# A change to a kernel

A Trainium2 kernel in raw Bass. Each change is traced through the code before it is run; then its result is given, and at the end why.

## The inputs

From the reference program:

~~~python
kernel_name = 'mk_adaln_d1_jaxref_r8_8c77eb'
~~~

The reference program's inputs, by name, type and shape:

~~~text
L0_attn_x: float32 [4, 512, 128]
L0_attn_Wd_q_w: float32 [128, 64]
L0_attn_Wd_q_b: float32 [64]
L0_attn_Wu_q_w: float32 [64, 128]
L0_attn_Wu_q_b: float32 [128]
L0_attn_Wq_r_w: float32 [64, 128]
L0_attn_Wq_r_b: float32 [128]
L0_attn_Wk_r_w: float32 [128, 128]
L0_attn_Wk_r_b: float32 [128]
L0_attn_Wd_kv_w: float32 [128, 64]
L0_attn_Wd_kv_b: float32 [64]
L0_attn_Wu_k_w: float32 [64, 128]
L0_attn_Wu_k_b: float32 [128]
L0_attn_Wu_v_w: float32 [64, 128]
L0_attn_Wu_v_b: float32 [128]
L0_attn_Wo_w: float32 [128, 128]
L0_attn_Wo_b: float32 [128]
L0_ffn_Wqkv: float32 [6, 128, 3072]
L0_ffn_q_scale: float32 [6, 64]
L0_ffn_k_scale: float32 [6, 64]
L0_ffn_Wo: float32 [6, 1024, 128]
L0_ffn_ln_g: float32 [6, 128]
L0_ffn_ln_b: float32 [6, 128]
L0_ffn_W1: float32 [6, 128, 682]
L0_ffn_b1: float32 [6, 682]
L0_ffn_W2: float32 [6, 341, 128]
L0_ffn_b2: float32 [6, 128]
L0_c: float32 [4, 128]
L0_wmod: float32 [128, 768]
~~~

## The kernel

This version passes the check below. Parts that the changes do not touch are left out, as marked.

~~~python
import itertools
from contextlib import ExitStack
import numpy as np
import concourse.bass as bass
from concourse import mybir
F32 = mybir.dt.float32
F32R = mybir.dt.float32r
BF16 = mybir.dt.bfloat16
ALU = mybir.AluOpType
ACT = mybir.ActivationFunctionType
AX_X = mybir.AxisListType.X
AX_XY = mybir.AxisListType.XY
P = 128
B, T, D = 4, 512, 128
TT = T // P
AH, AD = 16, 8
AQ = 64
AG = 4
NG = AH // AG
DEPTH, H, DH, WIN = 6, 16, 64, 32
INNER = H * DH
HP = H // 2
NWIN = T // WIN
DI = int(D * 4 * 2 / 3)
DI_CHUNKS = [(c, min(P, DI - c)) for c in range(0, DI, P)]
NC = len(DI_CHUNKS)
EPS = 1e-5
NEG = -1e30
GT = 4
WCH = INNER // 2
NRAW, NSWAP, NSQ = 4, 4, 4
SC = 32
HU = H // 2
MU = HU // 2
UT = 2 * MU
LT = 2 * B * UT
LB = 2 * B * TT
NT = DEPTH * LT
NB = DEPTH * LB
LAG = GT + 4
BATCH = 2 * TT
VEC = {}
# ... lines 43 to 50 left out
NVEC = len(VEC)
class Once:
    def __init__(self, engine):
        self.engine, self.passed = engine, {}
    def wait_ge(self, sem, value):
        if value > self.passed.get(sem.name, 0):
            self.passed[sem.name] = value
            self.engine.wait_ge(sem, value)
class Ring:
    def __init__(self, banks, filled, emptied):
        self.banks, self.filled, self.emptied = banks, filled, emptied
        self.turn, self.order, self.by, self.nth, self.counts = {}, [], {}, {}, {}
    def take(self, by, *step):
        self.turn[step] = len(self.order)
        self.order.append(step)
        self.counts[by] = self.nth[step] = self.counts.get(by, 0) + 1
        self.by[step] = by
    def bank(self, *step):
        return self.banks[self.turn[step] % len(self.banks)]
    def fills(self, *step):
        return self.filled
    def empties(self, *step):
        return self.emptied[self.by[step]]
    def full(self, *step):
        return self.filled, self.turn[step] + 1
    def empty(self, *step):
        return self.empties(*step), self.nth[step]
    def free(self, *step):
        k = self.turn[step] - len(self.banks)
        return self.empty(*self.order[k]) if k >= 0 else (self.filled, 0)
def order_a():
    steps = [("mod",)]
# ... lines 83 to 97 left out
    def maxima(b, g):
        for t in range(TT):
            for h in range(g * AG, g * AG + AG):
                steps.append(("maxima", b, h, t))
                yield
    def finish(b):
        for step in (("oT", b), ("proj", b), ("norm2", b)):
            steps.append(step)
            yield
        steps.append(("rT", b))
    for _ in prepare(0):
        pass
    for _ in maxima(0, 0):
# ... lines 111 to 145 left out
        for _ in later:
            pass
        finishing = finish(b)
    for _ in finishing:
        pass
    return steps
def tile(n):
    i, n = divmod(n, LT)
    k, j = divmod(n, UT)
    return i, k // 2, k % 2, j // MU, (k % 2) * MU + j % MU
def where(n):
    i, n = divmod(n, LB)
    k, t = divmod(n, TT)
    return i, k // 2, k % 2, t
FIRST = tuple((0, kind, half) for kind, half in ((0, 0), (1, 0), (0, 1), (1, 1), ("v", 0), ("v", 1), ("w1", 0),
                                                 ("w1", 1)))
def order_b():
    steps = [("split", *FIRST[0]), ("load", *FIRST[2]), ("split", *FIRST[1]), ("load", *FIRST[3])]
    steps += [("load_wo", 0, 0), ("load_wo", 0, 1), ("load_w2", 0), ("shift_parts", 0)]
    side = {}
    def at(n, *step):
        side.setdefault(n, []).append(step)
    for i in range(DEPTH):
# ... lines 169 to 182 left out
        for half in range(2):
# ... lines 184 to 191 left out
            m = n + 1 + 3 + NC + half
            at(m, "load", i + 1, "w1", half)
            at(m + 1, "split", i + 1, "w1", half)
        at(n + 2 + 3 + NC, "load_w2", i + 1)
    def project():
        for n in range(NT + LAG):
            if n % GT == 0 and 1 <= n <= NT:
                steps.append(("square_sums", n // GT - 1))
            if n >= LAG:
                steps.append(("scale", n - LAG))
            if n % GT == 3 and GT < n <= NT + 3:
                steps.append(("norm_parts", n // GT - 1))
            if (n + 1) % (2 * UT) == 0 and n + 1 < NT:
                steps.append(("shift_parts", (n + 1) // (2 * UT)))
            if n < NT:
                steps.append(("heads", n))
            if n % 2 == 0 and 4 <= n < NT + 4:
                steps.append(("rotate", n - 4))
                steps.append(("rotate", n - 3))
            if n % 2 == 1 and n < NT:
                steps.append(("swap", n - 1))
            if n % GT == 1 and GT < n <= NT + 1:
                steps.append(("norms", n // GT - 1))
            if n % GT == 3 and GT < n <= NT + 3:
                steps.append(("norm_rows", n // GT - 1))
            yield
    def aside(n):
        steps.extend(side.pop(n, []))
    def attention():
        steps.append(("values", 0))
        steps.append(("scores", 0))
        steps.append(("sums", 0))
        for n in range(NB):
            yield
            steps.append(("blocks", n))
            steps.append(("move", n))
            if n + 1 < NB:
                steps.append(("scores", n + 1))
            aside(n - 0.5)
            yield
            if n + 1 < NB:
                steps.append(("values", n + 1))
                steps.append(("sums", n + 1))
            if n:
                steps.append(("product", n - 1))
            steps.append(("apply", n))
            aside(n)
        steps.append(("product", NB - 1))
    projecting = project()
    for n in range(2 * UT + 1):
        next(projecting)
        k = 2 + n // 2
        if n % 2 == 0 and k < len(FIRST):
            steps.append(("split", *FIRST[k]))
            if k + 2 < len(FIRST):
                steps.append(("load", *FIRST[k + 2]))
    for _ in attention():
        next(projecting, None)
    for n in sorted(side):
        aside(n)
    return steps
def build(nc, a, out):
    ctx = ExitStack()
    sem = lambda name: ctx.enter_context(nc.semaphore(name))
    def sb(scope, name, shape, dt=F32):
        return scope.enter_context(nc.sbuf_tensor(name, shape, dt))
    psum = ctx.enter_context(nc.psum_tensor("psum", [P, 8, 512], F32))
    bank = lambda i: psum[:, i, :]
    def ring(name, banks):
        return Ring([bank(i) for i in banks], sem(f"s_{name}_filled"),
                    {by: sem(f"s_{name}_emptied_{by}") for by in ("dve", "act")})
    ident = sb(ctx, "ident", [P, P])
    vecs = sb(ctx, "vecs", [P, NVEC])
    xT = sb(ctx, "xT", [P, B, T])
    rT = sb(ctx, "rT", [P, B, T])
    mod = sb(ctx, "mod", [P, 6, B])
    stats = sb(ctx, "stats", [P, TT, 6])
# ... lines 269 to 272 left out
    xn = sb(ctx, "xn", [P, TT, P])
    vec = lambda key, n=P: vecs[0:n, VEC[key]:VEC[key] + 1]
    xn_all = xn[:, :, :].rearrange("p t d -> p (t d)")
    sa = ExitStack()
# ... lines 277 to 322 left out
    wo = sb(ctx, "wo", [P, HP, D])
# ... lines 324 to 328 left out
    raw = sb(ctx, "raw", [P, NRAW, T])
    swapped = sb(ctx, "swapped", [P, NSWAP, T])
# ... lines 331 to 345 left out
    sdiff = sb(ctx, "sdiff", [P, HU, 2 * WIN])
    px = sb(ctx, "px", [P, 2, HU, WIN])
    pt = sb(ctx, "pt", [P, 2, HU, WIN])
    pxT = sb(ctx, "pxT", [P, 2, 2, HU, WIN])
# ... lines 350 to 374 left out
    s_mod = sem("s_mod_op")
    s_stats, s_mv, s_std, s_rstd, s_xn = (sem(f"s_{n}") for n in ("stats", "mv", "std", "rstd", "xn"))
    s_qk = sem("s_qk")
    s_hi = sem("s_hi")
# ... lines 379 to 385 left out
    def before(plan, kind, step):
        return sum(s[0] == kind for s in plan[:plan.index(step)])
    maxima_before = {s: [t for t in plan_a[:plan_a.index(s)] if t[0] == "maxima"][-1] for s in plan_a
                     if s[0] == "spread"}
# ... lines 390 to 397 left out
    for step in plan_b:
        if step[0] in ("values", "apply", "token_major", "feature_major", "gate", "write_out"):
            bank_b.take("act", *step)
        if step[0] in ("product", "up", "down"):
# ... lines 402 to 408 left out
        if step[0] == "split":
            splits.append(step[1:])
    s_cb = sem("s_constants_b_loaded")
    s_wraw = [sem("s_wraw0_loaded"), sem("s_wraw1_loaded")]
    s_wo = [sem("s_wo0_loaded"), sem("s_wo1_loaded")]
    s_w2 = sem("s_w2_loaded")
    s_fill_p, s_fill_d = sem("s_fills_pool"), sem("s_fills_dve")
    s_split_d, s_split_p = sem("s_split_dve"), sem("s_split_pool")
    s_xhi, s_xlo = sem("s_xs_hi"), sem("s_xs_lo")
    s_heads, s_raw, s_sq, s_cos = sem("s_heads"), sem("s_raw"), sem("s_sq"), sem("s_cos")
    s_swap = [sem(f"s_swap{k}") for k in range(NSWAP // 2)]
    s_sin, s_rot = sem("s_sin"), sem("s_rotated")
    s_ssum, s_nsq, s_ln, s_y0 = sem("s_square_sums"), sem("s_nsq"), sem("s_ln"), sem("s_rnorm_guess")
    s_newton, s_parts = sem("s_rnorm_op"), sem("s_rn_parts")
    s_scb, s_smax, s_sdiff, s_px = sem("s_scores"), sem("s_smax"), sem("s_sdiff"), sem("s_px")
    s_sum, s_pn, s_pt, s_pxT = sem("s_prob_sums"), sem("s_pn"), sem("s_pt"), [sem("s_pxT_even"), sem("s_pxT_odd")]
    s_v0z = sem("s_v0_zeros")
    s_v0 = [sem("s_v0_even"), sem("s_v0_odd")]
    s_rd = sem("s_rd")
    s_xs = sem("s_xs")
    s_statsb, s_mvb, s_var, s_rstdb, s_nmr, s_xnb = (sem(f"s_{n}_b") for n in ("stats", "mv", "var", "rstd", "nmr", "xn"))
    s_hn, s_hhi, s_hlo = sem("s_hn"), sem("s_hn_hi"), sem("s_hn_lo")
    s_y = sem("s_y")
    s_out = sem("s_out")
    NFIRST = len(FIRST)
    def split_done(i, kind, half):
        k = splits.index((i, kind, half))
        return (s_split_d, 2 * k + 2) if k < NFIRST else (s_split_p, 2 * (k - NFIRST) + 2)
    def split_begun(i, kind, half):
        s, n = split_done(i, kind, half)
        return s, n - 1
    def raw_loaded(i, kind, half):
        k = loads.index((i, kind, half))
        return s_wraw[k % 2], 16 * (k // 2 + 1)
    def v0_loaded(n):
        return s_v0[n % 2], 16 * sum(1 if m % TT == 0 else 2 for m in range(n % 2, n + 1, 2))
    def last_heads(i, which, half):
        return i * LT + (B - 1) * 2 * UT + half * UT + which * MU + MU - 1
    def last_unit(i, half):
        return i * LB + (B - 1) * BATCH + half * TT + TT - 1
    def scaled_tile(n, j):
        return (n // TT) * UT + MU + j
    def tensor(engine):
        pe = Once(engine)
        def transpose_tiles(into, src):
            for t in range(TT):
                m = engine.transpose(into[:, t * P:(t + 1) * P], src(t), ident[:, :])
            return m
        def mm3(into, lhs, rhs):
            engine.matmul(into, lhs[0], rhs[0], start=True, stop=False)
            engine.matmul(into, lhs[0], rhs[1], start=False, stop=False)
            return engine.matmul(into, lhs[1], rhs[0], start=False, stop=True)
        pe.wait_ge(s_const, 32)
        for step in plan_a:
            kind, *k = step
            if bank_a.turn.get(step) is not None:
                bk, fills = bank_a.bank(*step), bank_a.fills(*step)
            if kind == "mod":
# ... lines 467 to 471 left out
            elif kind == "xT":
                pe.wait_ge(s_x, 48)
                pe.wait_ge(*bank_a.free(*step))
                transpose_tiles(bk, lambda t: x0[:, k[0] * TT + t, :]).then_inc(fills, 1)
            elif kind == "hT":
                pe.wait_ge(s_xn, TT * nth_a["norm", k[0]] + (TT - 1) * before(plan_a, "norm2", ("norm", k[0])))
                pe.wait_ge(*bank_a.free(*step))
                transpose_tiles(bk, lambda t: xn[:, t, :]).then_inc(fills, 1)
            elif kind == "ct":
                b, n = k
# ... lines 482 to 485 left out
            elif kind == "rope":
# ... lines 487 to 491 left out
                pe.wait_ge(*bank_a.free(*step))
                engine.matmul(bk, w, src[:, :], start=True, stop=True).then_inc(fills, 1)
            elif kind == "v":
                pe.wait_ge(*bank_a.free(*step))
# ... lines 496 to 543 left out
            elif kind == "divide":
                b, g = k
                pe.wait_ge(s_sums, nth_a["sums", b, g])
                pe.wait_ge(*bank_a.free(*step))
                transpose_tiles(bk, lambda t: oG[:, t * P:(t + 1) * P]).then_inc(fills, 1)
            elif kind == "oT":
                pe.wait_ge(*bank_a.empty("divide", k[0], NG - 1))
                pe.wait_ge(*bank_a.free(*step))
                transpose_tiles(bk, lambda t: otok[:, t, :, :].rearrange("p h d -> p (h d)")).then_inc(fills, 1)
            elif kind == "proj":
                pe.wait_ge(*bank_a.empty("oT", k[0]))
                pe.wait_ge(*bank_a.free(*step))
                engine.matmul(bk, wo_a[:, :], oT[:, :], start=True, stop=True).then_inc(fills, 1)
            elif kind == "norm2":
                pe.wait_ge(s_x1, k[0] + 1)
                pe.wait_ge(*bank_a.free(*step))
                transpose_tiles(bk, lambda t: xT[:, k[0], t * P:(t + 1) * P]).then_inc(fills, 1)
            elif kind == "rT":
                pe.wait_ge(*bank_a.empty("norm2", k[0]))
                pe.wait_ge(*bank_a.free(*step))
                transpose_tiles(bk, lambda t: xn[:, t, :]).then_inc(fills, 1)
        pe.wait_ge(*end_a)
        pe.wait_ge(s_cb, 64)
        for step in plan_b:
# ... lines 568 to 587 left out
            elif kind == "norms":
# ... lines 589 to 591 left out
                pe.wait_ge(*bank_n.free(*step))
                transpose_tiles(into, lambda t: nsq[:, t * P:(t + 1) * P]).then_inc(bank_n.fills(*step), 1)
            elif kind == "norm_rows":
                g, = k
# ... lines 596 to 608 left out
            elif kind == "scores":
# ... lines 610 to 615 left out
                for j in range(MU):
                    pe.wait_ge(*bank_n.empty("scale", scaled_tile(n, j)))
                    for s_ in range(2):
                        for w_ in range(2):
                            win, m_ = 4 * t + 2 * w_ + s_, half * MU + j
                            last = j == MU - 1 and s_ == 1 and w_ == 1
                            m = engine.matmul(bank(4)[64 * w_:64 * w_ + 64, (j * 2 + s_) * 64:][:, 0:64],
                                              qz[:, m_, win, :, :].rearrange("p h q -> p (h q)"),
                                              kT[:, m_, win * WIN:(win + 2) * WIN], start=False, stop=last,
                                              skip_group_check=True)
                m.then_inc(s_scb, 1)
            elif kind == "values":
                n, = k
                i, b, half, t = where(n)
                pe.wait_ge(*split_done(i, "v", half))
                pe.wait_ge(*bank_b.free(*step))
                mm3(bk, [p_[:, b % 2, WIN + t * P:WIN + (t + 1) * P] for p_ in (xs_hi, xs_lo)],
                    [w_[:, half, :] for w_ in (wv_hi, wv_lo)]).then_inc(fills, 1)
            elif kind == "apply":
                n, = k
                pe.wait_ge(s_pxT[n % 2], 128 * (n // 2 + 1))
                pe.wait_ge(s_v0z, n // TT + 1)
                pe.wait_ge(*v0_loaded(n))
                pe.wait_ge(*bank_b.empty("values", n))
                pe.wait_ge(*bank_b.free(*step))
                for j in range(MU):
                    for s_ in range(2):
                        for hp in range(2):
                            m = engine.matmul(bk[64 * hp:64 * hp + 64, (2 * j + s_) * 64:(2 * j + s_) * 64 + 64],
                                              (v1 if s_ else v0)[:, n % 2, 2 * j + hp, :], pxT[:, hp, :, 2 * j + s_, :],
                                              start=True, stop=True)
                m.then_inc(fills, 1)
            elif kind == "product":
                n, = k
                i, b, half, t = where(n)
                pe.wait_ge(*bank_b.empty("apply", n))
                pe.wait_ge(s_wo[half], 16 * (i + 1))
                pe.wait_ge(*bank_b.free(*step))
                for j in range(MU):
                    m = engine.matmul(bk[:, 0:P], wo[:, half * MU + j, :], onT[:, j, :], start=j == 0, stop=j == MU - 1)
                m.then_inc(fills, 1)
            elif kind == "token_major":
                f, = k
                pe.wait_ge(s_xs, 2 * (f + 1))
                pe.wait_ge(*bank_b.free(*step))
                transpose_tiles(bk, lambda t: xs[:, t * P:(t + 1) * P]).then_inc(fills, 1)
            elif kind == "feature_major":
                f, = k
                pe.wait_ge(s_xnb, f + 1)
                pe.wait_ge(*bank_b.free(*step))
                transpose_tiles(bk, lambda t: xn[:, t, :]).then_inc(fills, 1)
            elif kind in ("gate", "up"):
                f, c = k
                c0, n = DI_CHUNKS[c]
                c0 += DI if kind == "gate" else 0
                pe.wait_ge(s_hlo, f + 1)
                pe.wait_ge(*split_done(f // B, "w1", 0))
                pe.wait_ge(*split_done(f // B, "w1", 1))
                pe.wait_ge(*bank_b.free(*step))
                mm3(bk[0:n, :], (w1_hi[:, c0:c0 + n], w1_lo[:, c0:c0 + n]), (hn_hi[:, :], hn_lo[:, :])).then_inc(fills, 1)
# ... lines 676 to 682 left out
                    m = engine.matmul(bk, w2[0:n, c, :], hid[0:n, c, :], start=c == 0, stop=c == NC - 1)
                m.then_inc(fills, 1)
            elif kind == "write_out":
                b, = k
                pe.wait_ge(s_y, b + 1)
                pe.wait_ge(*bank_b.free(*step))
                transpose_tiles(bk, lambda t: xT[:, b, t * P:(t + 1) * P]).then_inc(fills, 1)
    halves = ((slice(0, 64), 0), (slice(64, P), 1))
    mod_made = (s_mod, 8)
    def last_norm(step):
        norms = [s for s in plan_a[:plan_a.index(step)] if s[0] in ("norm", "norm2")]
        return (("hT" if norms[-1][0] == "norm" else "rT"), norms[-1][1]) if norms else None
    def norms_to(step):
        return sum(s[0] in ("norm", "norm2") for s in plan_a[:plan_a.index(step) + 1])
    def swapped_in(n):
        return s_swap[n // 2 % 2], 64 * (n // 4 + 1)
    def vector(engine):
        dve = Once(engine)
        def normalise(step, src):
            n = norms_to(step)
            if last_norm(step):
                dve.wait_ge(*bank_a.full(*last_norm(step)))
            for t in range(TT):
                engine.bn_stats(stats[:, t, :], src(t)).then_inc(s_stats, 1)
            dve.wait_ge(s_stats, TT * n)
            for t in range(TT):
                engine.bn_aggr(mv[:, t, :], stats[:, t, :]).then_inc(s_mv, 1)
            dve.wait_ge(s_std, n)
            engine.reciprocal(rstd[:, :], rstd[:, :]).then_inc(s_rstd, 1)
            dve.wait_ge(s_rstd, n)
            for t in range(TT):
                m = engine.tensor_scalar(xn[:, t, :], src(t), mv[:, t, 0:1], rstd[:, t:t + 1], ALU.subtract, ALU.mult)
                if t < TT - 1:
                    m.then_inc(s_xn, 1)
            return m
        dve.wait_ge(s_const, 32)
        for step in plan_a:
            kind, *k = step
            if bank_a.turn.get(step) is not None:
                bk, empties = bank_a.bank(*step), bank_a.empties(*step)
            if kind == "mod":
# ... lines 724 to 744 left out
            elif kind == "norm":
                normalise(step, lambda t: x0[:, k[0] * TT + t, :]).then_inc(s_xn, 1)
            elif kind == "rope":
                b, n, j = k
# ... lines 749 to 818 left out
            elif kind == "norm2":
                dve.wait_ge(*bank_a.full(*step))
                normalise(step, lambda t: bk[:, t * P:(t + 1) * P]).then_inc(empties, 1)
        dve.wait_ge(*end_a)
        engine.memset(qz[:, :, :, :, :], 0.0).then_inc(s_fill_d, 1)
        engine.memset(pxT[:, :, :, :, :], 0.0).then_inc(s_fill_d, 1)
        for step in plan_b:
            kind, *k = step
            if step in bank_b.turn:
                bk, empties = bank_b.bank(*step), bank_b.empties(*step)
            if kind == "split":
                if splits.index(step[1:]) < NFIRST:
                    hi_, lo_ = w_parts[k[1]](k[2])
                    w_ = w_raw[:, loads.index(step[1:]) % 2, 0:hi_.shape[1]]
                    dve.wait_ge(*raw_loaded(*k))
                    engine.tensor_copy(hi_, w_).then_inc(s_split_d, 1)
                    dve.wait_ge(*split_begun(*k))
                    engine.tensor_tensor(lo_, w_, hi_.bitcast(F32), ALU.subtract).then_inc(s_split_d, 1)
            elif kind == "shift_parts":
                f, = k
                for j, (rows, late) in enumerate(halves):
                    hi_, lo_ = (w_[rows, f % 2, WIN + late:] for w_ in (xs_hi, xs_lo))
                    dve.wait_ge(s_xhi, 2 * f + j + 1)
                    engine.tensor_tensor(lo_, rT[rows, f % B, 0:T - late], hi_.bitcast(F32), ALU.subtract).then_inc(s_xlo, 1)
            elif kind == "heads":
                n, = k
# ... lines 845 to 860 left out
            elif kind == "scale":
                n, = k
                _, _, half, which, m_ = tile(n)
                slot, nb, r_ = n % (2 * GT), bank_n.bank(*step), n // (2 * UT)
                dve.wait_ge(s_fill_d, 1)
                dve.wait_ge(s_rot, n + 1)
                dve.wait_ge(s_scb, (r_ - 1) * BATCH + half * TT + TT)
                dve.wait_ge(*bank_n.full(*step))
                if which == 0:
                    for hp in range(2):
                        s_ = slice(64 * hp, 64 * hp + 64)
                        m = engine.tensor_tensor(qz[s_, m_, :, hp, :], u[s_, slot, :].rearrange("p (w q) -> p w q", q=WIN),
                                                 nb[s_, :].rearrange("p (w q) -> p w q", q=WIN), ALU.mult)
                    m.then_inc(bank_n.empties(*step), 1)
                else:
                    engine.tensor_tensor(kT[:, m_, WIN:], u[:, slot, :], nb, ALU.mult).then_inc(bank_n.empties(*step), 1)
            elif kind == "scores":
                n, = k
                sv = bank(4).rearrange("p (k j) -> p k j", j=2 * WIN)
                mb = smax[:, :].rearrange("p (k o) -> p k o", o=1).broadcast_to([P, HU, 2 * WIN])
                dve.wait_ge(s_scb, n + 1)
                engine.tensor_reduce(smax[:, :], sv, AX_X, ALU.max).then_inc(s_smax, 1)
                dve.wait_ge(s_smax, n + 1)
                dve.wait_ge(s_px, n)
                engine.tensor_tensor(sdiff[:, :, :], sv, mb, ALU.subtract).then_inc(s_sdiff, 1)
            elif kind == "sums":
                n, = k
                dve.wait_ge(s_px, n + 1)
                engine.tensor_reduce(rd[:, :], px[:, :, :, :].rearrange("p b k j -> p k b j"), AX_XY, ALU.add).then_inc(s_sum, 1)
                dve.wait_ge(s_sum, n + 1)
                engine.reciprocal(rd[:, :], rd[:, :]).then_inc(s_rd, 1)
            elif kind == "blocks":
                n, = k
                if n:
                    dve.wait_ge(s_pxT[(n - 1) % 2], 128 * ((n - 1) // 2 + 1))
                dve.wait_ge(s_pn, n + 1)
                engine.transpose(pt[:, :, :, :].rearrange("p b k q -> p (b k q)"),
                                 px[:, :, :, :].rearrange("p b k q -> p (b k q)")).then_inc(s_pt, 1)
            elif kind == "product":
                n, = k
                i, b, half, t = where(n)
                r_ = rT[:, b, t * P:(t + 1) * P].rearrange("p (w s q) -> p w s q", w=2, s=2)
                if half:
                    dve.wait_ge(*bank_b.empty("product", n - TT))
                dve.wait_ge(*bank_b.full(*step))
                engine.tensor_tensor(r_, bk[:, 0:P].rearrange("p (s w q) -> p w s q", w=2, s=2), r_,
                                     ALU.add).then_inc(empties, 1)
            elif kind == "statistics":
                f, = k
                dve.wait_ge(s_xnb, f)
# ... lines 911 to 935 left out
            elif kind == "write_out":
                b, = k
                dve.wait_ge(*bank_b.empty("down", (DEPTH - 1) * B + b))
                engine.scalar_tensor_tensor(out=xT[:, b, :], in0=rT[:, b, :], scalar=mod[:, 5, b:b + 1], in1=xT[:, b, :],
                                            op0=ALU.mult, op1=ALU.add).then_inc(s_y, 1)
    def scalar(engine):
        act = Once(engine)
        act.wait_ge(s_const, 32)
        for step in plan_a:
# ... lines 945 to 947 left out
            if kind == "mod":
                act.wait_ge(s_x, 48)
                engine.activation(sig[:, :], cT[:, :], ACT.Exp, scale=-1.0).then_inc(s_sig, 1)
            elif kind == "xT":
                act.wait_ge(*bank_a.full(*step))
# ... lines 953 to 1006 left out
        for step in plan_b:
            kind, *k = step
            if step in bank_b.turn:
                bk, empties = bank_b.bank(*step), bank_b.empties(*step)
            if kind == "shift_parts":
# ... lines 1012 to 1015 left out
                if f >= B:
                    act.wait_ge(*bank_b.empty("down", f - B))
                for rows, late in halves:
                    engine.copy(xs_hi[rows, f % 2, WIN + late:], rT[rows, f % B, 0:T - late]).then_inc(s_xhi, 1)
            elif kind == "heads":
                n, = k
                i, _, _, which, _ = tile(n)
                if n >= NRAW:
                    act.wait_ge(*swapped_in(n - NRAW))
                act.wait_ge(s_heads, n + 1)
                engine.mul(raw[:, n % NRAW, :], bank(n % 2), vec(("ks" if which else "qs", i))).then_inc(s_raw, 1)
                act.wait_ge(s_ssum, (n - NSQ) // GT + 1)
                engine.activation(sq[:, n % NSQ, :], bank(n % 2), ACT.Square).then_inc(s_sq, 1)
# ... lines 1029 to 1034 left out
            elif kind == "norms":
                g, = k
                act.wait_ge(*bank_n.empty(*step))
                engine.activation(rn_y, rn_x, ACT.Ln).then_inc(s_ln, 1)
                act.wait_ge(s_ln, g + 1)
                engine.activation(rn_y, rn_y, ACT.Exp, scale=-0.5).then_inc(s_y0, 1)
            elif kind == "norm_rows":
                g, = k
                if g >= 2:
                    act.wait_ge(*bank_n.full("scale", (g - 2) * GT + GT - 1))
                act.wait_ge(*bank_n.full(*step))
                engine.copy(rnT[:, g % 2, :], bank_n.bank(*step)[0:4 * GT, :]).then_inc(bank_n.empties(*step), 1)
            elif kind == "scores":
                n, = k
                act.wait_ge(s_pt, n)
                act.wait_ge(s_sdiff, n + 1)
                engine.activation(px[:, :, :, :].rearrange("p b k j -> p k b j"),
                                  sdiff[:, :, :].rearrange("p k (b j) -> p k b j", b=2), ACT.Exp,
                                  scale=8.0).then_inc(s_px, 1)
            elif kind == "values":
                n, = k
                act.wait_ge(s_fill_p, 8)
                if n:
                    act.wait_ge(*v0_loaded(n - 1))
                if n >= 2:
                    act.wait_ge(*bank_b.full("apply", n - 2))
                act.wait_ge(*bank_b.full(*step))
                engine.copy(v1[:, n % 2, :, :], bk.rearrange("p (h d) -> p h d", d=DH)).then_inc(empties, 1)
            elif kind == "apply":
                n, = k
                if n:
                    act.wait_ge(*bank_b.full("product", n - 1))
                act.wait_ge(*bank_b.full(*step))
                engine.copy(onT[:, :, :].rearrange("p k c -> p (k c)"), bk).then_inc(empties, 1)
            elif kind == "shifted":
# ... lines 1070 to 1074 left out
                engine.copy(xs[64:P, 0:1], zeroc[64:P, :])
                for rows, late in halves:
                    engine.copy(xs[rows, late:], rT[rows, f % B, 0:T - late]).then_inc(s_xs, 1)
            elif kind == "token_major":
                f, = k
                if f:
                    act.wait_ge(*bank_b.full("feature_major", f - 1))
                act.wait_ge(s_out, 16 * (f - (DEPTH - 1) * B))
                act.wait_ge(*bank_b.full(*step))
                engine.copy(xn_all, bk).then_inc(empties, 1)
# ... lines 1085 to 1109 left out
            elif kind == "write_out":
                b, = k
                act.wait_ge(*bank_b.full("feature_major", (DEPTH - 1) * B + b))
                act.wait_ge(*bank_b.full(*step))
                engine.copy(xn_all, bk).then_inc(empties, 1)
    def gpsimd(engine):
# ... lines 1116 to 1133 left out
        for step in plan_b:
            kind, *k = step
            if kind == "split":
                if splits.index(step[1:]) >= NFIRST:
# ... lines 1138 to 1145 left out
                    else:
                        pool.wait_ge(s_heads, last_heads(i - 1, w, half) + 1)
                    engine.tensor_copy(hi_, w_).then_inc(s_split_p, 1)
                    pool.wait_ge(*split_begun(*k))
                    engine.tensor_tensor(lo_, w_, hi_.bitcast(F32), ALU.subtract).then_inc(s_split_p, 1)
            elif kind == "sums":
                n, = k
                pool.wait_ge(s_rd, n + 1)
                r_ = rd[:, :].rearrange("p (b k j) -> p b k j", b=1, j=1).broadcast_to([P, 2, HU, WIN])
                engine.tensor_tensor(px[:, :, :, :], px[:, :, :, :], r_, ALU.mult).then_inc(s_pn, 1)
            elif kind == "rotate":
                n, = k
# ... lines 1158 to 1162 left out
                pool.wait_ge(s_cos, n + 1)
                engine.tensor_tensor(u[:, slot, :], u[:, slot, :], swapped[:, s_, :], ALU.add).then_inc(s_rot, 1)
            elif kind == "norm_parts":
                g, = k
# ... lines 1167 to 1177 left out
                if g:
                    pool.wait_ge(*bank_n.full("norm_rows", g - 1))
                engine.tensor_copy(r_hi.bitcast(F32R), r_).then_inc(s_newton, 1)
                pool.wait_ge(s_newton, 5 * g + 5)
                engine.tensor_tensor(r_lo, r_, r_hi, ALU.subtract).then_inc(s_parts, 1)
            elif kind == "values":
                n, = k
                if n % TT == 0:
                    if n >= 2:
                        pool.wait_ge(*bank_b.full("apply", n - 2))
                    engine.memset(v0[0:WIN, n % 2, :, :], 0.0).then_inc(s_v0z, 1)
            elif kind == "statistics":
# ... lines 1190 to 1198 left out
    def sync(engine):
        sp = Once(engine)
        def load(i, w, half):
            k_ = loads.index((i, w, half))
            src = a["w1"][i, :, half * DI:(half + 1) * DI] if w == "w1" else \
                a["wqkv"][i, :, (2 if w == "v" else w) * INNER + half * WCH:][:, 0:WCH]
            if k_ >= 2:
                sp.wait_ge(*split_done(*loads[k_ - 2]))
            engine.dma_start(w_raw[:, k_ % 2, 0:src.shape[1]], src).then_inc(s_wraw[k_ % 2], 16)
        engine.dma_start(ident[:, :], a["ident"]).then_inc(s_const, 16)
        engine.dma_start(vecs[:, :], a["vecs"]).then_inc(s_const, 16)
# ... lines 1210 to 1225 left out
        engine.dma_start(lam[:, :], a["lam"]).then_inc(s_a, 16)
        sp.wait_ge(*end_a)
        load(*FIRST[0])
        load(*FIRST[1])
# ... lines 1230 to 1233 left out
        for step in plan_b:
# ... lines 1235 to 1237 left out
            elif kind == "load_wo":
                i, half = k
                if i:
                    sp.wait_ge(*bank_b.full("product", last_unit(i - 1, half)))
                engine.dma_start(wo[:, half * HP // 2:(half + 1) * HP // 2, :],
                                 a["wo"][i, half * WCH:(half + 1) * WCH].rearrange("(m p) d -> p m d", p=P)
                                 ).then_inc(s_wo[half], 16)
            elif kind == "load_w2":
                i, = k
                if i:
                    sp.wait_ge(*bank_b.full("down", i * B - 1))
                for c, (c0, n) in enumerate(DI_CHUNKS):
                    engine.dma_start(w2[0:n, c, :], a["w2"][i, c0:c0 + n, :]).then_inc(s_w2, 16)
            elif kind == "swap":
                n, = k
                r_, s_ = n % NRAW, n % NSWAP
                sp.wait_ge(s_raw, n + 2)
                sp.wait_ge(s_rot, n - 2)
                for hp in range(2):
                    for half in range(2):
                        f, t_ = 64 * hp + 32 * half, 64 * hp + 32 * (1 - half)
                        engine.dma_start(swapped[t_:t_ + 32, s_:s_ + 2, :],
                                         raw[f:f + 32, r_:r_ + 2, :]).then_inc(s_swap[s_ // 2], 16)
            elif kind == "move":
                n, = k
                if n:
                    sp.wait_ge(*bank_b.full("apply", n - 1))
                else:
                    sp.wait_ge(s_fill_d, 2)
                sp.wait_ge(s_pt, n + 1)
                for w_ in range(2):
                    for hp in range(2):
                        for kb in range(2):
                            f, t_ = 64 * w_ + 32 * hp, 64 * w_ + 32 * kb
                            engine.dma_start(pxT[t_:t_ + 32, hp, w_, :, :],
                                             pt[f:f + 32, kb, :, :]).then_inc(s_pxT[n % 2], 16)
            elif kind == "values":
                n, = k
                now, last = v1[:, n % 2, :, :], v1[:, 1 - n % 2, :, :]
                if n >= 2:
                    sp.wait_ge(*bank_b.full("apply", n - 2))
                if n % TT:
                    sp.wait_ge(*bank_b.empty("values", n - 1))
                    engine.dma_start(v0[0:WIN, n % 2, :, :], last[P - WIN:P, :, :]).then_inc(s_v0[n % 2], 16)
                sp.wait_ge(*bank_b.empty("values", n))
                engine.dma_start(v0[WIN:P, n % 2, :, :], now[0:P - WIN, :, :]).then_inc(s_v0[n % 2], 16)
            elif kind == "write_out":
                b, = k
                sp.wait_ge(*bank_b.empty(*step))
                engine.dma_start(out[b].rearrange("(t p) d -> p t d", p=P), xn[:, :, :]).then_inc(s_out, 16)
        sp.wait_ge(s_out, 16 * B)
    block = ctx.enter_context(nc.Block())
    block.tensor(tensor)
# ... lines 1291 to 1295 left out
def constants():
    f = np.float32
    c = {"ident": np.eye(P, dtype=f)}
    pos = np.arange(T, dtype=f)[:, None]
    ids = np.arange(D // 2, dtype=f)
    theta = (f(10000.0) ** (f(-2.0) * ids) / f(D // 2)).astype(f)
    r = (pos * theta[None, :]).astype(f)
    c["ropec"] = np.ascontiguousarray(np.repeat(np.cos(r), 2, axis=1).T)
    sgn = np.where(np.arange(D) % 2 == 0, -1, 1).astype(f)
    c["ropes"] = np.ascontiguousarray(np.repeat(np.sin(r), 2, axis=1).T * sgn[:, None])
    selg, msel, onesc = np.zeros((P, NG, P), f), np.zeros((AH, NG, P), f), np.zeros((P, 1), f)
    lam = np.zeros((P, 2), f)
    for g in range(NG):
        for h in range(AG):
            for k in range(3):
                for d in range(AD):
                    selg[(AG * g + h) * AD + d, g, 32 * h + AD * k + d] = 1
            msel[AG * g + h, g, 32 * h + 3 * AD] = 1
    for h in range(AG):
        onesc[32 * h + 3 * AD, 0] = lam[32 * h + 3 * AD, 1] = 1
        lam[32 * h + 2 * AD:32 * h + 3 * AD, 0] = -1
        lam[32 * h + AD:32 * h + 2 * AD, 1] = -1
    c.update(selg=selg, msel=msel, onesc=onesc, lam=lam)
    half = np.arange(0, DH, 2, dtype=f)
    inv_freq = (f(1.0) / f(10000.0) ** (half / f(DH))).astype(f)
    t = np.arange(T, dtype=f)
    fr = (t[:, None] * inv_freq[None, :]).astype(f)
    fr = np.concatenate([fr, fr], -1)
    base = ((half + f(0.4 * DH)) / f(1.4 * DH)).astype(f)
    power = ((t - T // 2) / f(WIN // 2)).astype(f)
    sc = (base[None, :] ** power[:, None]).astype(f)
    sc = np.concatenate([sc, sc], -1)
    inv = (f(1.0) / sc).astype(f)
    s2 = np.where(np.arange(DH) < DH // 2, -1, 1).astype(f)
    two = lambda z: np.tile(z.astype(f).T, (2, 1))
    c["tabs"] = np.ascontiguousarray(np.stack([two(np.cos(fr) * sc), two(np.sin(fr) * sc * s2),
                                               two(np.cos(fr) * inv), two(np.sin(fr) * inv * s2)], axis=1))
    pairsel = np.zeros((P, SC), f)
    pairsel[0:64, 0] = 1
    pairsel[64:, 1] = 1
    c["pairsel"] = pairsel
    selr = np.zeros((16, 4, P), f)
    for k in range(4):
        for hp in range(2):
            for part in range(2):
                selr[8 * part + 2 * k + hp, k, 64 * hp:64 * hp + 64] = 1
    c["selr"] = selr
    q, j = np.arange(WIN)[:, None], np.arange(2 * WIN)[None, :]
    ok = (j >= q) & (j <= q + WIN)
    masks = np.zeros((P, 2, 4, 2, 2 * WIN), f)
    masks[:] = np.where(np.tile(ok, (4, 1)), 0.0, NEG)[:, None, None, None, :]
    masks[0:64, 1, :, 0, 0:WIN] = NEG
    c["masks"] = masks.reshape(P, 2, 512)
    return c
def kernel(**inputs):
    import concourse.bacc as bacc
    from concourse.bass_utils import run_bass_kernel_spmd
    x = {k.replace("L0_", ""): np.ascontiguousarray(v) for k, v in inputs.items()}
    pair = np.arange(D).reshape(-1, 2)[:, ::-1].reshape(-1)
    half = np.arange(DH).reshape(2, -1)[::-1].reshape(-1)
    arrays = constants()
    vecs = np.zeros((P, NVEC), np.float32)
    def put(key, v):
        vecs[0:len(v), VEC[key]] = v
    put("bq_c", x["attn_Wu_q_b"])
    put("bq_r", x["attn_Wq_r_b"])
    put("bq_s", x["attn_Wq_r_b"][pair])
    put("bk_c", x["attn_Wu_k_b"])
    put("bk_r", x["attn_Wk_r_b"])
    put("bk_s", x["attn_Wk_r_b"][pair])
    put("b_o", x["attn_Wo_b"])
    put("b_dq", x["attn_Wd_q_b"])
    put("b_dkv", x["attn_Wd_kv_b"])
    for i in range(DEPTH):
        for key, v in (("qs", x["ffn_q_scale"][i]), ("ks", x["ffn_k_scale"][i])):
            put((key, i), np.concatenate([v, v]))
        put(("g", i), x["ffn_ln_g"][i])
        put(("b", i), x["ffn_ln_b"][i])
        put(("b2", i), x["ffn_b2"][i])
        for c, (c0, n) in enumerate(DI_CHUNKS):
            put(("b1a", i, c), x["ffn_b1"][i, c0:c0 + n])
            put(("b1g", i, c), x["ffn_b1"][i, DI + c0:DI + c0 + n])
    arrays.update(
        vecs=vecs, x=x["attn_x"], cT=np.ascontiguousarray(x["c"].T), wmod=x["wmod"], wdq=x["attn_Wd_q_w"],
        wdkv=x["attn_Wd_kv_w"],
        wq3=np.stack([x["attn_Wu_q_w"], x["attn_Wq_r_w"], x["attn_Wq_r_w"][:, pair]]),
        wuk=x["attn_Wu_k_w"], wk2=np.stack([x["attn_Wk_r_w"], x["attn_Wk_r_w"][:, pair]]),
        wuv=x["attn_Wu_v_w"], wo_a=x["attn_Wo_w"], bv=x["attn_Wu_v_b"],
        wqkv=x["ffn_Wqkv"], wo=x["ffn_Wo"], w1=x["ffn_W1"],
        w2=x["ffn_W2"])
    nc = bacc.Bacc("TRN2", target_bir_lowering=False, num_devices=1)
    aps = {n: nc.dram_tensor(f"in_{n}", v.shape, mybir.dt.from_np(v.dtype), kind="ExternalInput").ap()
           for n, v in arrays.items()}
    out = nc.dram_tensor("out_x", (B, T, D), F32, kind="ExternalOutput").ap()
    build(nc, aps, out)
    r = run_bass_kernel_spmd(nc, [{f"in_{n}": v for n, v in arrays.items()}], core_ids=[0])
    return r.results[0]["out_x"]
~~~

## The check

Each version is built for the chip and then run in the instruction-level simulator with its race detector on. The run must end, and the outputs must be finite and agree with the reference within bounds. A version can fail by a data race, a semaphore race, a deadlock, NaN or inf, wrong values, a read of memory that it has not written, or a refusal by the build. The simulator fills memory that was never written with NaN and refuses most reads of bytes that still belong to an earlier tile.

## Change 1, to the kernel above

~~~diff
--- before.py
+++ after.py
@@ -227,15 +227,18 @@
             steps.append(("move", n))
             if n + 1 < NB:
                 steps.append(("scores", n + 1))
+            if n:
+                steps.append(("apply", n - 1))
             aside(n - 0.5)
             yield
+            steps.append(("fetch", n))
             if n + 1 < NB:
                 steps.append(("values", n + 1))
                 steps.append(("sums", n + 1))
             if n:
                 steps.append(("product", n - 1))
-            steps.append(("apply", n))
             aside(n)
+        steps.append(("apply", NB - 1))
         steps.append(("product", NB - 1))
     projecting = project()
     for n in range(2 * UT + 1):
@@ -250,7 +253,7 @@
     for n in sorted(side):
         aside(n)
     return steps
-def build(nc, a, out):
+def build(nc, a, scratch, out):
     ctx = ExitStack()
     sem = lambda name: ctx.enter_context(nc.semaphore(name))
     def sb(scope, name, shape, dt=F32):
@@ -421,7 +424,8 @@
     s_ssum, s_nsq, s_ln, s_y0 = sem("s_square_sums"), sem("s_nsq"), sem("s_ln"), sem("s_rnorm_guess")
     s_newton, s_parts = sem("s_rnorm_op"), sem("s_rn_parts")
     s_scb, s_smax, s_sdiff, s_px = sem("s_scores"), sem("s_smax"), sem("s_sdiff"), sem("s_px")
-    s_sum, s_pn, s_pt, s_pxT = sem("s_prob_sums"), sem("s_pn"), sem("s_pt"), [sem("s_pxT_even"), sem("s_pxT_odd")]
+    s_sum, s_pn, s_pt = sem("s_prob_sums"), sem("s_pn"), sem("s_pt")
+    s_moved, s_pxT = ([sem(f"s_{n}_{k}") for k in ("even", "odd")] for n in ("moved", "pxT"))
     s_v0z = sem("s_v0_zeros")
     s_v0 = [sem("s_v0_even"), sem("s_v0_odd")]
     s_rd = sem("s_rd")
@@ -633,7 +637,7 @@
                     [w_[:, half, :] for w_ in (wv_hi, wv_lo)]).then_inc(fills, 1)
             elif kind == "apply":
                 n, = k
-                pe.wait_ge(s_pxT[n % 2], 128 * (n // 2 + 1))
+                pe.wait_ge(s_pxT[n % 2], 32 * (n // 2 + 1))
                 pe.wait_ge(s_v0z, n // TT + 1)
                 pe.wait_ge(*v0_loaded(n))
                 pe.wait_ge(*bank_b.empty("values", n))
@@ -695,7 +699,7 @@
     def norms_to(step):
         return sum(s[0] in ("norm", "norm2") for s in plan_a[:plan_a.index(step) + 1])
     def swapped_in(n):
-        return s_swap[n // 2 % 2], 64 * (n // 4 + 1)
+        return s_swap[n // 2 % 2], 32 * (n // 4 + 1)
     def vector(engine):
         dve = Once(engine)
         def normalise(step, src):
@@ -892,7 +896,7 @@
             elif kind == "blocks":
                 n, = k
                 if n:
-                    dve.wait_ge(s_pxT[(n - 1) % 2], 128 * ((n - 1) // 2 + 1))
+                    dve.wait_ge(s_moved[(n - 1) % 2], 16 * ((n - 1) // 2 + 1))
                 dve.wait_ge(s_pn, n + 1)
                 engine.transpose(pt[:, :, :, :].rearrange("p b k q -> p (b k q)"),
                                  px[:, :, :, :].rearrange("p b k q -> p (b k q)")).then_inc(s_pt, 1)
@@ -1253,24 +1257,27 @@
                 r_, s_ = n % NRAW, n % NSWAP
                 sp.wait_ge(s_raw, n + 2)
                 sp.wait_ge(s_rot, n - 2)
-                for hp in range(2):
-                    for half in range(2):
-                        f, t_ = 64 * hp + 32 * half, 64 * hp + 32 * (1 - half)
-                        engine.dma_start(swapped[t_:t_ + 32, s_:s_ + 2, :],
-                                         raw[f:f + 32, r_:r_ + 2, :]).then_inc(s_swap[s_ // 2], 16)
+                for odd in range(2):
+                    engine.dma_start(swapped[1 - odd::2, s_:s_ + 2, :], raw[odd::2, r_:r_ + 2, :]).then_inc(s_swap[s_ // 2], 16)
             elif kind == "move":
+                n, = k
+                if n >= 2:
+                    sp.wait_ge(s_pxT[n % 2], 32 * (n // 2))
+                sp.wait_ge(s_pt, n + 1)
+                engine.dma_start(scratch[n % 2], pt[:, :, :, :].rearrange("p b k q -> p (b k q)")).then_inc(s_moved[n % 2], 16)
+            elif kind == "fetch":
                 n, = k
                 if n:
                     sp.wait_ge(*bank_b.full("apply", n - 1))
                 else:
                     sp.wait_ge(s_fill_d, 2)
-                sp.wait_ge(s_pt, n + 1)
+                sp.wait_ge(s_moved[n % 2], 16 * (n // 2 + 1))
                 for w_ in range(2):
-                    for hp in range(2):
-                        for kb in range(2):
-                            f, t_ = 64 * w_ + 32 * hp, 64 * w_ + 32 * kb
-                            engine.dma_start(pxT[t_:t_ + 32, hp, w_, :, :],
-                                             pt[f:f + 32, kb, :, :]).then_inc(s_pxT[n % 2], 16)
+                    for kb in range(2):
+                        rows = slice(64 * w_ + 32 * kb, 64 * w_ + 32 * kb + 32)
+                        src = scratch[n % 2, 64 * w_:64 * w_ + 64, kb * HU * WIN:(kb + 1) * HU * WIN]
+                        engine.dma_start(pxT[rows, :, w_, :, :].rearrange("p h k q -> p h (k q)"),
+                                         src.rearrange("(h c) x -> c h x", h=2)).then_inc(s_pxT[n % 2], 16)
             elif kind == "values":
                 n, = k
                 now, last = v1[:, n % 2, :, :], v1[:, 1 - n % 2, :, :]
@@ -1327,7 +1334,7 @@
     sc = np.concatenate([sc, sc], -1)
     inv = (f(1.0) / sc).astype(f)
     s2 = np.where(np.arange(DH) < DH // 2, -1, 1).astype(f)
-    two = lambda z: np.tile(z.astype(f).T, (2, 1))
+    two = lambda z: np.tile(z.astype(f).T[np.arange(DH).reshape(2, -1).T.reshape(-1)], (2, 1))
     c["tabs"] = np.ascontiguousarray(np.stack([two(np.cos(fr) * sc), two(np.sin(fr) * sc * s2),
                                                two(np.cos(fr) * inv), two(np.sin(fr) * inv * s2)], axis=1))
     pairsel = np.zeros((P, SC), f)
@@ -1352,7 +1359,9 @@
     from concourse.bass_utils import run_bass_kernel_spmd
     x = {k.replace("L0_", ""): np.ascontiguousarray(v) for k, v in inputs.items()}
     pair = np.arange(D).reshape(-1, 2)[:, ::-1].reshape(-1)
-    half = np.arange(DH).reshape(2, -1)[::-1].reshape(-1)
+    turn = np.arange(DH).reshape(2, -1).T.reshape(-1)
+    wqkv = x["ffn_Wqkv"].reshape(DEPTH, D, 3 * H, DH)
+    wqkv = np.concatenate([wqkv[:, :, :2 * H][..., turn], wqkv[:, :, 2 * H:]], axis=2).reshape(DEPTH, D, 3 * INNER)
     arrays = constants()
     vecs = np.zeros((P, NVEC), np.float32)
     def put(key, v):
@@ -1368,7 +1377,7 @@
     put("b_dkv", x["attn_Wd_kv_b"])
     for i in range(DEPTH):
         for key, v in (("qs", x["ffn_q_scale"][i]), ("ks", x["ffn_k_scale"][i])):
-            put((key, i), np.concatenate([v, v]))
+            put((key, i), np.concatenate([v[turn], v[turn]]))
         put(("g", i), x["ffn_ln_g"][i])
         put(("b", i), x["ffn_ln_b"][i])
         put(("b2", i), x["ffn_b2"][i])
@@ -1381,12 +1390,13 @@
         wq3=np.stack([x["attn_Wu_q_w"], x["attn_Wq_r_w"], x["attn_Wq_r_w"][:, pair]]),
         wuk=x["attn_Wu_k_w"], wk2=np.stack([x["attn_Wk_r_w"], x["attn_Wk_r_w"][:, pair]]),
         wuv=x["attn_Wu_v_w"], wo_a=x["attn_Wo_w"], bv=x["attn_Wu_v_b"],
-        wqkv=x["ffn_Wqkv"], wo=x["ffn_Wo"], w1=x["ffn_W1"],
+        wqkv=np.ascontiguousarray(wqkv), wo=x["ffn_Wo"], w1=x["ffn_W1"],
         w2=x["ffn_W2"])
     nc = bacc.Bacc("TRN2", target_bir_lowering=False, num_devices=1)
     aps = {n: nc.dram_tensor(f"in_{n}", v.shape, mybir.dt.from_np(v.dtype), kind="ExternalInput").ap()
            for n, v in arrays.items()}
     out = nc.dram_tensor("out_x", (B, T, D), F32, kind="ExternalOutput").ap()
-    build(nc, aps, out)
+    scratch = nc.dram_tensor("scratch", (2, P, 2 * HU * WIN), F32, kind="Internal").ap()
+    build(nc, aps, scratch, out)
     r = run_bass_kernel_spmd(nc, [{f"in_{n}": v for n, v in arrays.items()}], core_ids=[0])
     return r.results[0]["out_x"]
~~~

### Trace

1. The hunks in the diff's order.
 - `order_b`/`attention`: `apply` of n-1 moves into the first half of trip n, `fetch` n is added, and the last `apply` is emitted after the loop. This changes the `bank_b` turns.
 - `build` takes `scratch`.
 - Semaphores: `s_moved` even/odd is added and `s_pxT` even/odd is kept.
 - PE `apply`: the wait on `s_pxT` goes from 128 to 32 per trip.
 - `swapped_in`: 64 becomes 32 per trip.
 - DVE `blocks`: it now waits on `s_moved`.
 - SP `swap`: two strided DMAs replace four.
 - SP `move`: `pt` goes to `scratch[n % 2]`. The new `fetch` takes scratch to `pxT`.
 - `tabs`, `wqkv` and the `qs`/`ks` vectors are permuted by `turn`.
 - `scratch` is an Internal DRAM tensor (2, 128, 512).

2. Order of the plan. The start is values0, scores0, sums0.
 - Trip 0: blocks0, move0, scores1, fetch0, values1, sums1.
 - Trip 1: blocks1, move1, scores2, apply0, fetch1, values2, sums2, product0.
 - Middle trip n: blocks n, move n, scores n+1, apply n-1, fetch n, values n+1, sums n+1, product n-1.
 - End: apply NB-2, fetch NB-1, product NB-2, apply NB-1, product NB-1.
 
 Does any wait point forward in this plan? `fetch` n waits for `bank_b.full("apply", n - 1)`, which is earlier. ACT, Pool and SP at `values` n wait for apply n-2, which sits in the first half of trip n-1, before values n in its second half. ACT `apply` n waits for product n-1, which comes in trip n, before apply n in trip n+1. PE `product` n-1 waits for the emptied apply n-1, also earlier. No cycle follows from the printed lines. The bank count of `bank_b` is left out, but `free` looks only at earlier turns.

3. Swap. For n=0: `swapped[1::2, 0:2]` takes `raw[0::2, 0:2]`, then `swapped[0::2]` takes `raw[1::2]`. The partition step is in dim 0 only, which the Trainium skill's DMA page asks for, with 64 rows per DMA. Two DMAs × 16 = 32, and `swapped_in` asks 32*(n//4+1): tile 0 needs 32 on semaphore 0, tile 2 needs 32 on semaphore 1, tile 4 needs 64 on semaphore 0. The counts agree, and reuse of a slot still waits for `s_rot`.

4. Are the values of the rotation preserved? `turn` is 0,32,1,33,…, so old features d and d+32 become neighbours 2d and 2d+1. Exchanging neighbours gives the old exchange of halves. `two` permutes all four tables, sign included, by the same order. q and k weights (heads 0 to 2H-1) and both scales are permuted too, while v is left alone. A q·k product and the norm over 64 features do not depend on a common permutation, and `pairsel` sums whole 64-row halves. The values agree. The removed `half` in `kernel` has no remaining printed reader.

5. `move` and `blocks`. Move n writes 512 floats per row, shape [128, 512], equal to `pt` flattened (2*8*32). It raises `s_moved[n % 2]` by 16. Blocks 1 waits for `s_moved[0]` ≥ 16, blocks 2 for `s_moved[1]` ≥ 16, blocks 3 for `s_moved[0]` ≥ 32. Each is exactly one DMA's full count per use, so overwriting `pt` is ordered. Fetch n waits for `s_moved[n % 2]` ≥ 16*(n//2+1), so DRAM is written before it is read.

6. Addresses of `fetch`. For w_=1, kb=1, rows are 96:128, the source rows are 64:128 and columns 256:512. `(h c) x -> c h x` gives [32, 2, 256], and the destination `p h (k q)` is [32, 2, 256]. Element (c, hp, x) comes from scratch row 64+32*hp+c, as the removed `pt[f:f + 32, kb]` did with f=64*w_+32*hp. The partition is in dim 0 on the SBUF side. The mapping is right.

7. Counting `s_pxT`. The loops are `for w_ in range(2)` and `for kb in range(2)`, with `.then_inc(s_pxT[n % 2], 16)` inside the inner one. That is four DMAs, 64 per fetch. Removing `hp` halves the former 128 to 64. PE `apply`, though, waits for `32 * (n // 2 + 1)`.
 - n=0: fetch0 takes `s_pxT[0]` to 64, and apply0 passes at 32.
 - n=1: `s_pxT[1]` behaves the same, 32 of 64.
 - n=2: the wait is 64, already reached by fetch0 alone, so apply2 is not held for fetch2 at all.
 - n=4: the wait is 96. After fetch0 and fetch2 the total is 128, so fetch4 is not needed.

8. Does another wait of PE cover the missing half? Apply0 also waits for `s_v0z`, `v0_loaded(0)` and emptied values 0. `v0_loaded` is a different DMA on the same SP queue, issued without waiting for fetch0's completion. The Trainium skill's DMA page states that completion is not FIFO per issuing engine and that intermediate semaphore values do not tell which bytes have landed. So nothing orders the four writes of `pxT` with the matmuls that read `pxT[:, hp, :, 2 * j + s_, :]`, all 128 partitions.

9. What can satisfy the 32? Four DMAs are issued back to back on one semaphore, with no wait between them, each adding 16 in pieces. The value 32 can come from any two, or from parts of all four. That is a wait which different increments can meet. From apply2 on, increments of an earlier fetch also suffice.

10. The second user is SP `move` n≥2: `sp.wait_ge(s_pxT[n % 2], 32 * (n // 2))`. Move2 asks 32 where fetch0 gives 64, so this wait alone does not order rewriting `scratch[0]` behind all of fetch0's reads either. Fetch1's wait for full apply0 adds nothing, because apply0 itself needed only 32. This is the same miscount.

11. Weighing. Rotation, layout, `s_moved`, swap counts and plan order close. The certain fault is 32 against 64 on `s_pxT`. It exists on every schedule at apply0: the wait on an ambiguous semaphore value is met before the matmul touches `pxT`, so the semaphore race is expected first. The data race on `pxT` follows immediately and is the close alternative, and wrong values would come only without a detector. The forecast is a failure as a semaphore race.

Verdict before the run: it fails with a semaphore race (chance of passing: 4 in 100).

### Result

The version failed with a semaphore race.

~~~text
SemaphoreRace: PE (I-1857) waits for semaphore $164 s_pxT_even >= 32, which can be met by SP (I-31277) (incremented it to 16), SP (I-31278) (incremented it to 32) and also by SP (I-31279) (incremented it to 48), SP (I-31280) (incremented it to 64): on hardware the wait may pass after either.
~~~

## Trying a fix

Steps 7 and 9 found it: four DMAs of `fetch`, `I-31277` to `I-31280`, raise `s_pxT_even` to 64 while `I-1857` waits for 32. Step 10 found the same slip in `move`. Both multipliers have to become 64, the full count of one fetch.

~~~diff
--- before.py
+++ after.py
@@ -638,5 +638,5 @@
             elif kind == "apply":
                 n, = k
-                pe.wait_ge(s_pxT[n % 2], 32 * (n // 2 + 1))
+                pe.wait_ge(s_pxT[n % 2], 64 * (n // 2 + 1))
                 pe.wait_ge(s_v0z, n // TT + 1)
                 pe.wait_ge(*v0_loaded(n))
@@ -1263,5 +1263,5 @@
                 n, = k
                 if n >= 2:
-                    sp.wait_ge(s_pxT[n % 2], 32 * (n // 2))
+                    sp.wait_ge(s_pxT[n % 2], 64 * (n // 2))
                 sp.wait_ge(s_pt, n + 1)
                 engine.dma_start(scratch[n % 2], pt[:, :, :, :].rearrange("p b k q -> p (b k q)")).then_inc(s_moved[n % 2], 16)
~~~

Apply n now waits for all four writes of fetch n, and move n for all four reads of fetch n-2. Fetch n+2 waits behind apply n+1, so it cannot feed apply n's wait. Both larger counts are reached by increments already issued earlier in the plan, so no deadlock is added. What remains is a fault hidden so far, in the left-out asides, the odd-even swap or the permuted values; the printed lines give no sign of one. Chance of passing: 91 in 100.

The patched version passed the check.

The pass confirms, in the simulator, 64 as the count of one fetch; the patched version was not run on a chip. The patch cures the fault and gives up nothing of the change. No run tested the hunks separately: once `apply` waits for 64 per fetch, fetch n-1, which waits for apply n-2, already orders move n behind fetch n-2, so the `move` hunk is not proven necessary. No other printed wait on `s_pxT` needs mending.

## Why change 1 failed

A wait on a shared DMA semaphore proves that the data landed only at the full count of the DMAs in flight on it with no wait between them. The rule comes from the message. The Trainium skill's DMA page supports it: two DMAs in flight on one semaphore can fill a count early. Before the change eight moves of 16 matched the wait for 128.

A chip would be harmed (not run): matmuls could read `pxT` before all of it has landed.

The trace in hindsight. The forecast was right, by the right cause. Steps 7 and 9 decided it, and step 11 ranked the semaphore race ahead of the data race. Step 10's miscount in `move` was real in the failing version. The pass of the patched version supports, in the simulator, steps 3 to 5 on the swap, the permutation and `s_moved`, step 2 on the plan order, and step 6, whose addressing it keeps. The bank count of `bank_b` was left out, and step 2 said so.

To carry over. When a change regroups DMAs that share a semaphore, multiply the DMAs in the printed loops by 16 and compare the product with every wait on that semaphore, including waits that guard reuse of the source.
